# A change to a kernel

A Trainium2 kernel in raw Bass. Each change is traced through the code before it is run; then its result is given, and at the end why.

## The inputs

The reference program's inputs, by name, type and shape:

~~~text
L0_attn_x: float32 [16, 512, 256]
L0_attn_w_qkv: float32 [768, 256]
L0_attn_b_qkv: float32 [768]
L0_attn_w_proj: float32 [256, 256]
L0_attn_b_proj: float32 [256]
L0_attn_pos_independent: float32 [64, 2]
L0_ffn_kernel: bfloat16 [256, 256]
L0_ffn_input_scale: float32 [1]
L0_ffn_kernel_scale: float32 [1]
L0_ffn_bias: bfloat16 [256]
~~~

## The kernel

This version passes the check below. Parts that the changes do not touch are left out, as marked.

~~~python
from contextlib import ExitStack
import numpy as np
import concourse.bass as bass
from concourse import mybir
P = 128
B, T, C = 16, 512, 256
H, HD = 16, 16
TT = T // P
CT = C // P
G = 4
HU = H // G
BASE = 2500
EPS = 1e-5
K_SCORE = 112
K_ALL = 114
SLOTS = 11
CHUNKS = 6
WJ = [T - P * j for j in range(TT)]
SLOT_PLAN = [(0, h, 1) for h in range(4)] + [(1, h, 1) for h in range(4)] + [(2, 0, 2), (2, 2, 2), (3, 0, 4)]
LAST_SLOT = [3, 7, 9, 10]
CHUNK_PLAN = [(3, 0, 2, 1), (3, 2, 2, 1), (2, 0, 2, 1), (2, 2, 2, 1), (1, 0, 4, 2), (0, 0, 4, 4)]
V_AT = [(0, 1), (0, 3)]
T_AT = [(0, 5), (0, 7)]
QK_AT = [(0, 10), (1, 1), (1, 5), (1, 7)]
# ... lines 25 to 30 stand in the diff
E4_OVER = float(np.finfo(np.float32).max / np.float32(464.0))
F32 = mybir.dt.float32
F32R = mybir.dt.float32r
BF16 = mybir.dt.bfloat16
I32 = mybir.dt.int32
ALU = mybir.AluOpType
ACT = mybir.ActivationFunctionType
AX_X = mybir.AxisListType.X
def position_tables():
    dim = C // 2
    freqs = (1.0 / BASE ** (np.arange(dim, dtype=np.float64) / dim))[: dim - C // 4].astype(np.float32)
    angle = np.arange(T, dtype=np.float64)[None, :] * freqs.astype(np.float64)[:, None]
    c, s = np.cos(angle).reshape(8, 8, T), np.sin(angle).reshape(8, 8, T)
    q = np.concatenate([c, s], axis=1).reshape(P, T)
    k = np.concatenate([c - s, c + s], axis=1).reshape(P, T)
    return q.astype(np.float32), k.astype(np.float32)
def build(nc, x, w_qkv, b_qkv, w_proj, b_proj, pos, ffn_w, s_in, s_k, ffn_b, feat_q, feat_k, out):
    with ExitStack() as ctx:
# ... lines 49 to 52 left out
        def sem(name):
            return ctx.enter_context(nc.semaphore(name))
        STK = sb("stacks", [P, G, 2, HU, T], F32R)
        PROBS = sb("probs", [P, HU * sum(WJ)], F32)
        PJ = [PROBS[:, HU * sum(WJ[:j]):HU * sum(WJ[:j + 1])].rearrange("p (h n) -> p h n", h=HU) for j in range(TT)]
        X = sb("x_ring", [P, 4, TT, C], F32)
        XN = sb("xn", [P, TT, C], F32)
        XH = sb("xnT_hi", [P, CT, T], F32R)
        XL = sb("xnT_lo", [P, CT, T], F32R)
        QKP = sb("qk_parts", [P, 2, 4, 2, T], F32R)
        VA = sb("v_ones", [P, TT, H, 2, HD], F32)
        OT = sb("out_T", [P, 2, T], F32)
        AS = sb("attn", [P, 2, CT, T], F32)
        DEN = sb("denominators", [P, T // 8], F32)
        RDEN = sb("denominators_inv", [P, T // 8], F32)
        AH = sb("attn_hi", [P, CT, T], F32R)
        AL = sb("attn_lo", [P, CT, T], F32R)
        XB = sb("xnT_bf16", [P, CT, T], BF16)
        QZ = sb("quant_work", [P, 2, CT, T], F32)
        QT, QM = QZ[:, 0], QZ[:, 1]
        QE = XN[:, :, :].rearrange("p t c -> p (t c)").rearrange("p (a n) -> p a n", n=T)
        XQ = sb("xq", [P, CT, T], BF16)
        Y1 = XB[:, :, :].rearrange("p a n -> p (a n)").rearrange("p (t c) -> p t c", c=C)
        MX = sb("neg_max", [P, 2, HU, TT], F32)
        MP = sb("neg_max_parts", [P, 2, 2, HU * TT], F32)
        MTS = sb("neg_max_T", [2 * HU * TT, 2, P], F32R)
        ST6 = sb("bn_six", [P, TT, 6], F32)
        MV = sb("mean_var", [P, TT, 2], F32)
        VE = sb("var_eps", [P, TT], F32)
        RSTD = sb("rstd", [P, TT], F32)
        NH = sb("neg_half", [P, TT], F32)
# ... lines 84 to 86 left out
        PL = sb("w_projT_lo", [P, CT, C], F32R)
        KQ = sb("ffn_w_q", [P, CT, C], BF16)
        IDF = sb("ident_f32", [P, P], F32)
        IDB = sb("ident_bf16", [P, P], BF16)
        CMT = sb("causal_mask_T", [P, P], BF16)
        BQ = sb("b_qk", [P, 4], F32)
        BV = sb("b_v", [P, C], F32)
        BP = sb("b_proj", [P, C], F32)
        BF = sb("b_ffn", [P, C], BF16)
        SC = sb("ffn_scales", [P, 5], F32)
        POS = sb("pos_col", [P, 1], F32)
        RB = QE
        slabs = PROBS[:, :].rearrange("p (s n) -> p s n", n=T)
        w_raw = slabs[:, 0:3, :].rearrange("p s n -> p (s n)").rearrange("p (m c) -> p m c", c=C)
        wp_raw = AS[:, 0, 0, :].rearrange("p (b c) -> p b c", c=C)
# ... lines 102 to 109 stand in the diff
        PVB = ps("pv", [P, 512])
        MB = ps("misc", [P, 512])
        w_loaded = sem("weights_loaded")
        small_loaded = sem("small_inputs_loaded")
        consts_made = sem("constants_made")
        ident_steps = sem("identity_steps")
        feat_raw = sem("features_loaded_raw")
        setup_T = sem("setup_transposed")
        setup_hi = sem("setup_hi_written")
# ... lines 119 to 125 stand in the diff
        mv_done = sem("mean_var_done")
        ve_done = sem("var_eps_done")
        rstd_done = sem("rstd_done")
        xn_ready = sem("xn_ready")
        t_ready = sem("xnT_in_psum")
        xb_ready = sem("xnT_bf16_written")
        xh_ready = sem("xnT_hi_written")
        xl_ready = sem("xnT_lo_written")
        qk_ready = sem("qk_in_psum")
        qh_ready = sem("qk_hi_written")
        ql_ready = sem("qk_lo_written")
        qh_copied = sem("qk_hi_copied")
        ql_copied = sem("qk_lo_copied")
        stack_loaded = [sem(f"stack{g}_loaded") for g in range(G)]
        max_loaded = [sem(f"max{g}_in_stack") for g in range(G)]
# ... lines 141 to 156 left out
        div_done = sem("attn_divided")
# ... lines 158 to 163 left out
        qk_magic = sem("quant_guard_done")
# ... lines 165 to 173 left out
        pj_ready = sem("proj_in_psum")
# ... lines 175 to 179 left out
        def wait_alone(eng, always, *pairs):
            held = [(s, v if isinstance(v, int) else eng.compute_val(v)) for s, v in pairs]
            eng.wait_ge(*always)
            for s, v in held:
                eng.wait_ge(s, v)
        recips = nc.dram_tensor("recips", (H, T), F32, kind="Internal").ap()
        def attn_row(b):
            return AS[:, bass.ds(b % 2, 1), :, :].rearrange("p o a n -> p (o a) n")
        def x_slot(b):
            return X[:, bass.ds(b % 4, 1), :, :].rearrange("p o t c -> p (o t) c")
        block = ctx.enter_context(nc.Block())
        @block.sync
        def _(sp):
            def load_x(b):
                sp.dma_start(x_slot(b), x[bass.ds(b, 1), :, :].rearrange("o (t p) c -> p (o t) c", p=P)) \
                    .then_inc(x_loaded, 16)
            def load_stack(b, g):
                for h in range(HU):
                    r = 64 * (g % 2) + HD * h
                    for a in range(2):
                        sp.dma_start(STK[0:64, g, a, h, :].bitcast(F32),
                                     QKP[r:r + HD, g // 2, :, a, :].bitcast(F32)).then_inc(stack_loaded[g], 16)
            def load_max(b, g):
                sp.wait_ge(mts_ready, 4 * b + g + 1)
                sp.dma_start(STK[K_SCORE:K_ALL, g, 0, :, :].rearrange("p h n -> p (h n)").bitcast(F32),
                             MTS[:, g % 2, :].bitcast(F32)).then_inc(max_loaded[g], 16)
            def regroup(b, g, early):
# ... lines 207 to 210 left out
                for i in range(HU):
                    r = 64 * (g % 2) + HD * i
                    sp.dma_start(attn_row(b)[r:r + HD, g // 2, :],
                                 OT[32 * i:32 * i + HD, g % 2, :]).then_inc(ot_stored[g % 2], 16)
                sp.dma_start(DEN[32 * g:32 * g + 32, :], OT[HD:P:32, g % 2, :]).then_inc(den_loaded[g % 2], 16)
# ... lines 216 to 218 left out
            def spread_recips(b, last):
                if not last:
                    wait_alone(sp, (w_loaded, 16), (rc_stored, 16 * (b + 1)), (t_ready, 2 * (b + 3)))
                else:
                    sp.wait_ge(rc_stored, 16 * (b + 1))
                    sp.wait_ge(qm_done, B)
                    sp.wait_ge(div_done, b)
                for ct in range(CT):
                    src = recips[8 * ct:8 * ct + 8, :].unsqueeze(1).broadcast_to([8, HD, T])
                    sp.dma_start(RB[:, ct, :], src).then_inc(rb_loaded, 16)
            sp.sem_inc(out_stored, 16)
            sp.sem_inc(rb_loaded, 32)
            load_x(0)
            sp.dma_start(w_raw, w_qkv.rearrange("(m p) c -> p m c", p=P)).then_inc(w_loaded, 16)
            sp.dma_start(BQ[:, :], b_qkv[0:2 * C].rearrange("(m p) -> p m", p=P),
                         allow_slow_non_contiguous=True).then_inc(small_loaded, 16)
            sp.dma_start(SC[:, 0:1], s_in.partition_broadcast(P)).then_inc(small_loaded, 16)
            sp.dma_start(SC[:, 1:2], s_k.partition_broadcast(P)).then_inc(small_loaded, 16)
            sp.dma_start(BV[:, :], b_qkv[2 * C:3 * C].partition_broadcast(P)).then_inc(small_loaded, 16)
            sp.dma_start(BP[:, :], b_proj.partition_broadcast(P)).then_inc(small_loaded, 16)
            sp.dma_start(BF[:, :], ffn_b.partition_broadcast(P)).then_inc(small_loaded, 16)
            sp.dma_start(wp_raw, w_proj.rearrange("(m p) c -> p m c", p=P)).then_inc(small_loaded, 16)
# ... lines 241 to 267 stand in the diff
                    sp.wait_ge(st_ready, 44 * b)
                load_stack(b, 3)
                load_max(b, 1)
                if not first:
                    regroup(b - 1, 3, False)
                load_max(b, 2)
                regroup(b, 0, first)
                if not last:
                    wait_alone(sp, (w_loaded, 16), (st_ready, 44 * b + 11),
                               (qh_copied, 4 * (b + 1) + 2), (ql_copied, 4 * (b + 1) + 2))
                    load_stack(b + 1, 0)
                if not first:
                    store_recips(b - 1)
                    spread_recips(b - 1, last)
                if not last:
                    sp.wait_ge(st_ready, 44 * b + 22)
                    load_stack(b + 1, 1)
                load_max(b, 3)
                regroup(b, 1, first)
                if not last:
                    wait_alone(sp, (w_loaded, 16), (st_ready, 44 * b + 33),
                               (qh_copied, 4 * (b + 1) + 4), (ql_copied, 4 * (b + 1) + 4))
                    load_stack(b + 1, 2)
                    load_max(b + 1, 0)
                regroup(b, 2, first)
                if not first:
                    sp.wait_ge(out_ready, 2 * (b + 1))
                    sp.dma_start(out[bass.ds(b - 1, 1), :, :].rearrange("o (t p) c -> p (o t) c", p=P),
                                 x_slot(b + 3)).then_inc(out_stored, 16)
# ... lines 297 to 305 left out
            sp.dma_start(out[B - 1:B, :, :].rearrange("o (t p) c -> p (o t) c", p=P), x_slot(B - 1)) \
# ... lines 307 to 309 left out
        def _(pe):
# ... lines 311 to 322 left out
            def job_T(b, ct):
                if ct == 0:
                    pe.wait_ge(xn_ready, b + 1)
                misc((xl_ready, 2 * b + ct + 1))
                for t in range(TT):
                    last = nc.tensor.transpose(MB[:, P * t:P * t + P], XN[:, t, P * ct:P * ct + P], IDF[:, :])
                last.then_inc(t_ready, 1)
            def job_QK(b, m):
# ... lines 331 to 334 left out
                split3(MB[:, :], (lambda ct: WH[:, ct, col:col + P], lambda ct: WL[:, ct, col:col + P]),
                       (lambda ct: XH[:, ct, :], lambda ct: XL[:, ct, :]), T).then_inc(qk_ready, 1)
# ... lines 337 to 346 left out
            def job_PJ(b, i):
# ... lines 348 to 350 left out
                by_tokens(i, AH, AL, lambda ct: PH[:, ct, :], lambda ct: PL[:, ct, :]).then_inc(pj_ready, 1)
            def job_FF(b, i):
                if i == 0:
                    pe.wait_ge(xq_ready, b + 1)
                    pe.wait_ge(kq_made, 1)
                misc((y1_ready, 2 * b + i + 1))
                for t in (2 * i, 2 * i + 1):
                    for ct in range(CT):
                        last = mm(MB[:, C * (t % 2):C * (t % 2) + C], XQ[:, ct, P * t:P * t + P], KQ[:, ct, :],
                                  start=(ct == 0), stop=(ct == CT - 1))
                last.then_inc(ff_ready, 1)
            def job_MT(b, g):
                pe.wait_ge(mp_ready, 4 * b + g + 1)
                misc((mts_ready, 4 * b + g + 1))
                nc.tensor.transpose(MB[0:2 * HU * TT, 0:P], MP[:, g % 2, :, :].rearrange("p a b -> p (a b)"),
                                    IDF[:, :]).then_inc(mt_ready, 1)
            def scores(b, g, c, early=False):
# ... lines 368 to 373 stand in the diff
                buf = SB_[c % 2]
                for i in range(nh):
                    h, o = h0 + i, w * (i % per)
                    mm(buf[:, i // per, o:o + w], STK[0:K_SCORE, g, 0, h, P * qt:P * qt + P],
                       STK[0:K_SCORE, g, 1, h, 0:w], start=True, stop=False)
                    last = mm(buf[:, i // per, o + w - P:o + w], CMT[:, :], IDB[:, :], start=False, stop=True)
                last.then_inc(s_ready, 1)
            def scores_T(b, g, k, first):
                j, h0, nh = SLOT_PLAN[k]
                w = WJ[j]
                if k == 0:
                    pe.wait_ge(max_loaded[g], 16 * (b + 1))
                if not (first and g == 0 and k < 2):
                    pe.wait_ge(exp_done, 44 * b + 11 * g + k - 1)
                bank = STB[(11 * g + k) % 2]
                for i in range(nh):
                    h = h0 + i
                    last = mm(bank[:, w * i:w * i + w], STK[0:K_ALL, g, 1, h, P * j:P * j + P],
                              STK[0:K_ALL, g, 0, h, P * j:T], start=True, stop=True)
                last.then_inc(st_ready, 1)
            def pv(b, g, j, first):
                pe.wait_ge(mask_done, 16 * b + 4 * g + j + 1)
                if j == 0:
                    if g == 0:
                        pe.wait_ge(va_ready, 2 * (b + 1))
                    if not (first and g == 0):
                        pe.wait_ge(ot_ready, 4 * b + g)
                for i in range(HU):
                    last = mm(PVB[32 * i:32 * i + 32, P * j:T],
                              VA[:, j, HU * g + i, :, :].rearrange("p a d -> p (a d)"),
                              PJ[j][:, i, :], start=(j == 0), stop=(j == TT - 1))
                last.then_inc(pv_done, 1)
            pe.sem_inc(pj_ready, 2)
            pe.wait_ge(ident_steps, 3)
            pe.wait_ge(w_loaded, 16)
            for n in range(4):
                ct, half = n // 2, n % 2
                for m in range(3):
                    last = nc.tensor.transpose(SB_[n // 2][:, n % 2, P * m:P * m + P],
                                               w_raw[:, 3 * half + m, P * ct:P * ct + P], IDF[:, :])
                last.then_inc(setup_T, 1)
            pe.wait_ge(small_loaded, 16 * 8)
            for ct in range(CT):
                for m in range(2):
                    last = nc.tensor.transpose(STB[ct][:, P * m:P * m + P], wp_raw[:, m, P * ct:P * ct + P], IDF[:, :])
                last.then_inc(setup_T, 1)
            for ct in range(CT):
                job_T(0, ct)
# ... lines 422 to 428 stand in the diff
            job_MT(0, 0)
            for c in range(CHUNKS):
                scores(0, 1, c, True)
            def body(b, first, last):
                if not first:
                    bank_read[0] = last_job(b)
                for g in range(G):
                    nb, ng = (b, g + 2) if g < 2 else (b + 1, g - 2)
                    ahead = not (last and g >= 2)
                    for k in range(SLOTS):
                        scores_T(b, g, k, first)
# ... lines 440 to 447 stand in the diff
                            job_MT(*((b, g + 1) if g < 3 else (b + 1, 0)))
                        if (g, k) in T_AT and not last:
                            job_T(b + 1, T_AT.index((g, k)))
                        if (g, k) in QK_AT and not last:
                            job_QK(b + 1, QK_AT.index((g, k)))
                        if (g, k) in FF_AT:
# ... lines 454 to 463 stand in the diff
            with pe.Fori(1, B - 1) as b:
                last_job = lambda b: ((out_ready, 2 * b),)
                body(b, False, False)
            body(B - 1, False, True)
            for j in (2, 3):
                pv(B - 1, 3, j, False)
            for i in range(2):
                job_PJ(B - 1, i)
        @block.scalar
        def _(act):
            A = nc.scalar.activation
            act.dma_start(fq_raw, feat_q).then_inc(feat_raw, 16)
            act.dma_start(fk_raw, feat_k).then_inc(feat_raw, 16)
            act.dma_start(POS[:, :], pos.rearrange("a b -> (a b)").rearrange("(p o) -> p o", o=1)) \
# ... lines 478 to 482 left out
            def QK_evac(b, m, first):
                act.wait_ge(qk_ready, 4 * b + m + 1)
                if not first:
                    for g in ((0, 1) if m < 2 else (2, 3)):
                        act.wait_ge(stack_loaded[g], 128 * b)
                bias = [0, 2, 1, 3][m]
                A(qk_part(m, 0, 0), MB[:, :], ACT.Identity, bias=BQ[:, bias:bias + 1]).then_inc(qh_ready, 1)
                act.wait_ge(qh_ready, 4 * b + m + 1)
                A(qk_part(m, 0, 1), qk_part(m, 0, 0).bitcast(F32), ACT.Copy).then_inc(qh_copied, 1)
            for n in range(4):
                ct, half = n // 2, n % 2
                act.wait_ge(setup_T, n + 1)
                src = SB_[n // 2][:, n % 2, 0:3 * P]
                if half == 0:
                    A(WH[:, ct, 0:C], src[:, 0:C], ACT.Copy, scale=HD ** -0.5)
                    A(WH[:, ct, C:3 * P], src[:, C:3 * P], ACT.Copy).then_inc(setup_hi, 1)
                else:
                    A(WH[:, ct, 3 * P:3 * C], src, ACT.Copy).then_inc(setup_hi, 1)
# ... lines 501 to 515 stand in the diff
                act.wait_ge(pv_done, 16 * b + 4 * g + 4)
                if not skip_wait:
                    act.wait_ge(ot_stored[g % 2], 64 * (2 * b + g // 2))
                    act.wait_ge(den_loaded[g % 2], 16 * (2 * b + g // 2))
                A(OT[:, g % 2, :], PVB[:, :], ACT.Copy).then_inc(ot_ready, 1)
            def body(b, first, last):
                for g in range(G):
                    for k in range(SLOTS):
                        j, h0, nh = SLOT_PLAN[k]
                        act.wait_ge(st_ready, 44 * b + 11 * g + k + 1)
                        if k in (0, 4, 8, 10) and not (first and g == 0):
                            act.wait_ge(pv_done, 16 * b + 4 * g + j - 3)
                        A(PJ[j][:, h0:h0 + nh, :], STB[(11 * g + k) % 2][:, 0:nh * WJ[j]]
# ... lines 529 to 535 stand in the diff
                            if i == 0 and not first:
                                act.wait_ge(xy_ready, b)
                            T_evac(b + 1, i)
                        if (g, k) in QK_AT and not last:
                            QK_evac(b + 1, QK_AT.index((g, k)), False)
                        if (g, k) in FF_AT:
                            i = FF_AT.index((g, k))
                            act.wait_ge(ff_ready, 2 * b + i + 1)
                            if i == 0 and not last:
                                act.wait_ge(qz_done, b + 2)
                            A(Y1[:, 2 * i:2 * i + 2, :], MB[:, :].rearrange("p (t c) -> p t c", c=C),
                              ACT.Identity, scale=SC[:, 3:4]).then_inc(y1_ready, 1)
            body(0, True, False)
            with act.Fori(1, B - 1) as b:
                body(b, False, False)
            body(B - 1, False, True)
            out_T(B - 1, 3, False)
        @block.vector
        def _(dve):
            V = nc.vector
            def stats(b):
                dve.wait_ge(x_loaded, 16 * (b + 1))
# ... lines 558 to 564 stand in the diff
            def normalise(b):
                dve.wait_ge(rstd_done, b + 1)
                dve.wait_ge(t_ready, 2 * b)
                dve.wait_ge(qm_done, b)
                for t in range(TT):
                    ins = V.tensor_scalar(XN[:, t, :], x_slot(b)[:, t, :], MV[:, t, 0:1], RSTD[:, t:t + 1],
                                          ALU.subtract, ALU.mult)
                ins.then_inc(xn_ready, 1)
            def T_lo(b, ct):
                dve.wait_ge(xh_ready, 2 * b + ct + 1)
                V.tensor_tensor(XL[:, ct, :], MB[:, :], XH[:, ct, :].bitcast(F32), ALU.subtract) \
                    .then_inc(xl_ready, 1)
            def QK_lo(b, m):
                bias = [0, 2, 1, 3][m]
                dve.wait_ge(qh_ready, 4 * b + m + 1)
                V.scalar_tensor_tensor(out=qk_part(m, 1, 0), in0=MB[:, :], scalar=BQ[:, bias:bias + 1],
                                       in1=qk_part(m, 0, 0).bitcast(F32), op0=ALU.add, op1=ALU.subtract) \
                    .then_inc(ql_ready, 1)
                dve.wait_ge(ql_ready, 4 * b + m + 1)
                V.tensor_copy(qk_part(m, 1, 1), qk_part(m, 1, 0).bitcast(F32)).then_inc(ql_copied, 1)
            def chunk_max(b, g, c):
                qt, h0, nh, per = CHUNK_PLAN[c]
                w = P * (qt + 1)
                buf = SB_[c % 2]
                src = (buf[:, :, 0:w] if per == 1 else buf[:, :, :].rearrange("p b (h w) -> p (b h) w", w=w)
                       if per == 2 else buf[:, 0, :].rearrange("p (h w) -> p h w", w=w))
                dve.wait_ge(s_ready, 24 * b + 6 * g + c + 1)
                V.tensor_reduce(MX[:, g % 2, h0:h0 + nh, qt], src, AX_X, ALU.max, negate=True) \
                    .then_inc(max_done, 1)
            def max_parts(b, g):
                p = g % 2
                mx = MX[:, p, :, :].rearrange("p h t -> p (h t)")
                dve.wait_ge(max_done, 24 * b + 6 * g + 6)
                V.tensor_copy(MP[:, p, 0, :].bitcast(F32R), mx).then_inc(mh_done, 1)
                dve.wait_ge(mh_done, 4 * b + g + 1)
                V.tensor_tensor(MP[:, p, 1, :], mx, MP[:, p, 0, :], ALU.subtract).then_inc(mp_ready, 1)
            def max_T(b, g):
                dve.wait_ge(mt_ready, 4 * b + g + 1)
                V.tensor_copy(MTS[:, g % 2, :], MB[0:2 * HU * TT, 0:P]).then_inc(mts_ready, 1)
            def v_evac(b, i, first):
                dve.wait_ge(v_ready, 2 * b + i + 1)
                if i == 0 and not first:
                    dve.wait_ge(pv_done, 16 * b)
                V.tensor_tensor(VA[:, 2 * i:2 * i + 2, :, 0, :],
                                MB[:, :].rearrange("p (t h d) -> p t h d", h=H, d=HD),
                                BV[:, :].rearrange("p (h d) -> p h d", d=HD).unsqueeze(1).broadcast_to([P, 2, H, HD]),
                                ALU.add).then_inc(va_ready, 1)
            def invert(b):
                for i in range(2):
                    dve.wait_ge(den_loaded[i], 32 * (b + 1))
                V.reciprocal(RDEN[:, :], DEN[:, :]).then_inc(rc_ready, 1)
            def divide(b):
                dve.wait_ge(rb_loaded, 32 * (b + 2))
# ... lines 618 to 624 stand in the diff
                dve.wait_ge(xy_ready, b + 1)
                xs = x_slot(b + 4)[:, 2 * i:2 * i + 2, :]
                V.tensor_tensor(xs, MB[:, :].rearrange("p (t c) -> p t c", c=C), xs, ALU.add) \
                    .then_inc(out_ready, 1)
            def quant_magic(b):
# ... lines 630 to 636 stand in the diff
                V.scalar_tensor_tensor(out=QM, in0=QE, scalar=E4_LEAST, in1=QM, op0=ALU.max, op1=ALU.mult) \
                    .then_inc(qm_done, 1)
            step = [0]
            def then(ins):
                step[0] += 1
# ... lines 642 to 661 stand in the diff
                dve.wait_ge(setup_hi, n + 1)
                if half == 0:
                    V.scalar_tensor_tensor(out=WL[:, ct, 0:C], in0=src[:, 0:C], scalar=HD ** -0.5,
                                           in1=WH[:, ct, 0:C].bitcast(F32), op0=ALU.mult, op1=ALU.subtract)
                    V.tensor_tensor(WL[:, ct, C:3 * P], src[:, C:3 * P], WH[:, ct, C:3 * P].bitcast(F32),
                                    ALU.subtract).then_inc(setup_lo, 1)
                else:
                    V.tensor_tensor(WL[:, ct, 3 * P:3 * C], src, WH[:, ct, 3 * P:3 * C].bitcast(F32),
                                    ALU.subtract).then_inc(setup_lo, 1)
            for ct in range(CT):
# ... lines 672 to 688 stand in the diff
            then(V.tensor_scalar(km, kt, E4_OVER, None, ALU.mult))
            then(V.tensor_scalar(km, km, 0.0, E4_MAGIC, ALU.mult, ALU.add))
            then(V.tensor_scalar(ke.bitcast(I32), kt.bitcast(I32), 0x7F800000, None, ALU.bitwise_and))
            then(V.scalar_tensor_tensor(out=km, in0=ke, scalar=E4_LEAST, in1=km, op0=ALU.max, op1=ALU.mult))
            then(V.tensor_tensor(kt, kt, km, ALU.add))
            V.tensor_tensor(KQ[:, :, :].rearrange("p a c -> p (a c)"), kt, km, ALU.subtract).then_inc(kq_made, 1)
            for c in range(CHUNKS):
# ... lines 696 to 706 stand in the diff
                    nb, ng = (b, g + 2) if g < 2 else (b + 1, g - 2)
                    ahead = not (last and g >= 2)
                    for k in range(SLOTS):
                        if k % 2 == 0 and ahead:
                            chunk_max(nb, ng, k // 2)
                        if (g, k) in V_AT:
                            v_evac(b, V_AT.index((g, k)), first)
                        if k == MT_AT[g] and not (last and g == 3):
                            max_T(*((b, g + 1) if g < 3 else (b + 1, 0)))
                        if (g, k) in T_AT and not last:
                            T_lo(b + 1, T_AT.index((g, k)))
                        if (g, k) in QK_AT and not last:
# ... lines 719 to 733 stand in the diff
            body(0, True, False, True)
            with dve.Fori(1, B - 2) as b:
                body(b, False, False, True)
            body(B - 2, False, False, False)
            body(B - 1, False, True, False)
            invert(B - 1)
            divide(B - 1)
            for i in range(2):
                result(B - 1, i)
        @block.gpsimd
        def _(pool):
            GP = nc.gpsimd
            def rstd(b):
                pool.wait_ge(ve_done, b + 1)
                GP.tensor_tensor(RSTD[:, :], VE[:, :], NH[:, :], ALU.pow).then_inc(rstd_done, 1)
            def quant_scale(b):
                wait_alone(pool, (ident_steps, 3), (xb_ready, 2 * (b + 1)))
                GP.tensor_scalar(QT, XB[:, :, :], SC[:, 2:3], 1.0, ALU.mult, ALU.mult).then_inc(qt_done, 1)
                GP.tensor_scalar(QM, XB[:, :, :], SC[:, 2:3], E4_OVER, ALU.mult, ALU.mult).then_inc(qz_done, 1)
                wait_alone(pool, (ident_steps, 3), (qz_done, b + 1))
                GP.tensor_scalar(QM, QM, 0.0, E4_MAGIC, ALU.mult, ALU.add).then_inc(qk_magic, 1)
            def quant_round(b):
                pool.wait_ge(qm_done, b + 1)
                GP.tensor_tensor(QT, QT, QM, ALU.add).then_inc(qr_done, 1)
            def quant_write(b):
                pool.wait_ge(qr_done, b + 1)
                pool.wait_ge(ff_ready, 2 * b)
                GP.tensor_tensor(XQ[:, :, :], QT, QM, ALU.subtract).then_inc(xq_ready, 1)
            def mask(b, g, j):
                wait_alone(pool, (ident_steps, 3), (exp_done, 44 * b + 11 * g + LAST_SLOT[j] + 1))
                d = PJ[j][:, :, 0:P]
                GP.affine_select(out=d, in_=d, compare_op=ALU.is_ge, fill=0.0, base=0,
                                 pattern=[[0, HU], [1, P]], channel_multiplier=-1).then_inc(mask_done, 1)
            def ffn_bias(b):
                pool.wait_ge(y1_ready, 2 * (b + 1))
                GP.tensor_tensor(Y1[:, :, :], Y1[:, :, :], BF[:, :].unsqueeze(1).broadcast_to([P, TT, C]),
                                 ALU.add).then_inc(y2_ready, 1)
            def add_ffn(b):
                pool.wait_ge(y2_ready, b + 1)
                pool.wait_ge(xp_ready, b + 1)
                xs = x_slot(b + 4)
                GP.tensor_tensor(xs, xs, Y1[:, :, :], ALU.add).then_inc(xy_ready, 1)
            def add_bias(b):
                pool.wait_ge(xn_ready, b + 1)
                xs = x_slot(b)
                GP.tensor_tensor(xs, xs, BP[:, :].unsqueeze(1).broadcast_to([P, TT, C]), ALU.add) \
                    .then_inc(xp_ready, 1)
            def attn_parts(b):
                pool.wait_ge(ah_ready, b + 1)
                GP.tensor_tensor(AL[:, :, :], attn_row(b), AH[:, :, :].bitcast(F32), ALU.subtract) \
                    .then_inc(al_ready, 1)
            pool.sem_inc(al_ready, 1)
            GP.memset(IDF[:, :], 0.0).then_inc(ident_steps, 1)
            pool.wait_ge(ident_steps, 1)
            GP.affine_select(out=IDF[:, :], in_=IDF[:, :], compare_op=ALU.not_equal, fill=1.0, base=0,
                             pattern=[[-1, P]], channel_multiplier=1).then_inc(ident_steps, 2)
            GP.memset(IDB[:, :], 0.0).then_inc(consts_made, 1)
            GP.memset(CMT[:, :], 0.0).then_inc(consts_made, 1)
            pool.wait_ge(consts_made, 2)
            GP.affine_select(out=IDB[:, :], in_=IDB[:, :], compare_op=ALU.not_equal, fill=1.0, base=0,
                             pattern=[[-1, P]], channel_multiplier=1).then_inc(consts_made, 1)
# ... lines 795 to 802 stand in the diff
            quant_round(0)
            quant_write(0)
            rstd(1)
            def body(b, first, last, more):
                for g in range(G):
                    if g == 0 and not first:
                        ffn_bias(b - 1)
                        add_ffn(b - 1)
                    if g == 1 and not last:
                        quant_scale(b + 1)
                    if g == 3 and not last:
                        quant_round(b + 1)
                    if g == 3 and more:
                        rstd(b + 2)
                    mask(b, g, 0)
                    if g == 1:
                        add_bias(b)
                    if g == 2 and not first:
                        attn_parts(b - 1)
                    if g == 3 and not last:
                        quant_write(b + 1)
# ... lines 824 to 836 left out
def kernel(**inputs):
# ... lines 838 to 850 left out
    args.append(nc.dram_tensor("out", (B, T, C), F32, kind="ExternalOutput").ap())
# ... lines 852 to 854 left out
~~~

## The check

Each version is built for the chip and then run in the instruction-level simulator with its race detector on. The run must end, and the outputs must be finite and agree with the reference within bounds. A version can fail by a data race, a semaphore race, a deadlock, NaN or inf, wrong values, a read of memory that it has not written, or a refusal by the build. The simulator fills memory that was never written with NaN and refuses most reads of bytes that still belong to an earlier tile. The race detector takes semaphore waits and drains, with what follows from them, as order. Queue order serves between TensorE's matmuls and transposes, except in the row-tile case below; on another engine it does not order a compute instruction's write after an earlier compute instruction's read, whatever the distance. It also counts as data races, when nothing orders them, two engines on one PSUM bank and 32-partition quadrant, reads included; two matmuls from different row tiles of one tiling mode into one bank and quadrant; and two Pool instructions in which different Q7 cores both read or both write the same 16 partitions, the cores being counted from each operand's start partition. A wait on an engine's compute instruction covers its earlier compute instructions. Most reads of SBUF or PSUM bytes last written under another tensor's name are refused, padding included.

## Change 1, to the kernel above

~~~diff
--- before.py
+++ after.py
@@ -25,6 +25,9 @@
 FF_AT = [(2, 5), (2, 7)]
 PJ_AT = [(3, 5), (3, 7)]
 MT_AT = [4, 3, 3, 3]
+INVERT_AT, DIVIDE_AT, STATS_AT, MAGIC_AT, NORM_AT = (1, 1), (2, 2), (2, 6), (2, 8), (3, 9)
+PV_AT = [7, 9, 0, 1]
+OUT_AT = 2
 MASKED = -1.0e30
 E4_LEAST = 2.0 ** -6
 E4_MAGIC = 1.5 * 2.0 ** 20
@@ -102,8 +105,7 @@
         fq_raw, fk_raw = AS[:, 1, 0, :], AS[:, 1, 1, :]
         kern_raw = XQ[:, 0, :].rearrange("p (a c) -> p a c", c=C)
         x_tail = X[:, 2:4, :, :].rearrange("p s t c -> p (s t c)")[:, 0:3 * T]
-        fq_parts = [slabs[:, 3:6, :].bitcast(F32R),
-                    QZ[:, :, :, :].rearrange("p a b n -> p (a b) n")[:, 0:3, :].bitcast(F32R)]
+        fq_parts = slabs[:, 3:6, :].bitcast(F32R)
         fk_parts = [slabs[:, 6:9, :].bitcast(F32R), x_tail.rearrange("p (r n) -> p r n", n=T).bitcast(F32R)]
         SB_ = [ps("score_a", [P, 2, 512]), ps("score_b", [P, 2, 512])]
         STB = [ps("scoreT_a", [P, 512]), ps("scoreT_b", [P, 512])]
@@ -119,7 +121,8 @@
         setup_lo = sem("setup_lo_written")
         setup_step = sem("setup_vector_steps")
         feat_parts = sem("feature_parts_made")
-        feat_loaded = sem("features_in_stacks")
+        ones_made = sem("ones_in_stacks")
+        feat_loaded = [sem(f"features{g}_in_stacks") for g in range(G)]
         kq_made = sem("ffn_weights_quantised")
         x_loaded = sem("x_loaded")
         bn_done = sem("bn_stats_done")
@@ -241,27 +244,36 @@
             sp.dma_start(kern_raw, ffn_w.rearrange("(m p) c -> p m c", p=P)).then_inc(small_loaded, 16)
             sp.wait_ge(x_loaded, 16)
             load_x(1)
+            def load_features(g):
+                for h in range(HU * g, HU * g + HU):
+                    r = 16 * (h % 8)
+                    if g < 2:
+                        sp.dma_start(STK[64:K_SCORE, g, 0, h % HU, :].bitcast(F32),
+                                     fq_parts[r:r + 16, :, :].bitcast(F32)).then_inc(feat_loaded[g], 16)
+                    sp.dma_start(STK[64:K_SCORE, g, 1, h % HU, :].bitcast(F32),
+                                 fk_parts[h // 8][r:r + 16, :, :].bitcast(F32)).then_inc(feat_loaded[g], 16)
+            sp.wait_ge(ones_made, 2)
+            sp.wait_ge(feat_parts, 2)
+            load_features(0)
+            load_features(1)
+            sp.wait_ge(qh_copied, 2)
+            sp.wait_ge(ql_copied, 2)
+            load_stack(0, 0)
+            load_stack(0, 1)
             sp.wait_ge(feat_parts, 4)
-            for g in range(G):
-                sp.dma_start(STK[K_SCORE:K_ALL, g, 1, :, :].bitcast(F32),
-                             fq_parts[1][0:2, 0:1, :].bitcast(F32).broadcast_to([2, HU, T])) \
-                    .then_inc(feat_loaded, 16)
-            for h in range(H):
-                r = 16 * (h % 8)
-                sp.dma_start(STK[64:K_SCORE, h // HU, 0, h % HU, :].bitcast(F32),
-                             fq_parts[h // 8][r:r + 16, :, :].bitcast(F32)) \
-                    .then_inc(feat_loaded, 16)
-            for g in range(3):
-                sp.wait_ge(qh_copied, 2 if g < 2 else 4)
-                sp.wait_ge(ql_copied, 2 if g < 2 else 4)
-                load_stack(0, g)
+            load_features(2)
             load_max(0, 0)
+            sp.wait_ge(qh_copied, 4)
+            sp.wait_ge(ql_copied, 4)
+            load_stack(0, 2)
+            load_features(3)
             def body(b, first, last, load):
                 if load:
                     if not first:
                         sp.wait_ge(out_stored, 16 * b)
                     else:
-                        sp.wait_ge(feat_loaded, 16 * (2 * H + G))
+                        for g in (2, 3):
+                            sp.wait_ge(feat_loaded[g], 16 * HU)
                     sp.wait_ge(x_loaded, 16 * (b + 2))
                     load_x(b + 2)
                 if not first:
@@ -368,6 +380,8 @@
                 qt, h0, nh, per = CHUNK_PLAN[c]
                 w = P * (qt + 1)
                 if c == 0:
+                    if isinstance(b, int) and b == 0:
+                        pe.wait_ge(feat_loaded[g], 16 * (2 * HU if g < 2 else HU))
                     pe.wait_ge(stack_loaded[g], 128 * (b + 1))
                 if not (early and g == 0 and c < 2):
                     pe.wait_ge(max_done, 24 * b + 6 * g + c - 1)
@@ -422,7 +436,6 @@
             pe.wait_ge(setup_lo, 6)
             for m in range(4):
                 job_QK(0, m)
-            pe.wait_ge(feat_loaded, 16 * (2 * H + G))
             pe.wait_ge(consts_made, 6)
             for c in range(CHUNKS):
                 scores(0, 0, c, True)
@@ -440,8 +453,8 @@
                         if k % 2 == 0 and ahead:
                             scores(nb, ng, k // 2)
                         pb, pg = (b, g - 1) if g else (b - 1, 3)
-                        if k < 2 and not (first and g == 0):
-                            pv(pb, pg, 2 + k, False)
+                        if k in PV_AT[2:] and not (first and g == 0):
+                            pv(pb, pg, PV_AT.index(k), False)
                         if (g, k) in V_AT:
                             job_V(b, V_AT.index((g, k)))
                         if k == MT_AT[g] and not (last and g == 3):
@@ -454,10 +467,8 @@
                             job_FF(b, FF_AT.index((g, k)))
                         if (g, k) in PJ_AT and not first:
                             job_PJ(b - 1, PJ_AT.index((g, k)))
-                        if k == 7:
-                            pv(b, g, 0, first)
-                        if k == 9:
-                            pv(b, g, 1, first)
+                        if k in PV_AT[:2]:
+                            pv(b, g, PV_AT.index(k), first)
             body(0, True, False)
             for read, value in bank_read[0]:
                 pe.wait_ge(read, value)
@@ -501,15 +512,9 @@
             for ct in range(CT):
                 act.wait_ge(setup_T, 5 + ct)
                 A(PH[:, ct, :], STB[ct][:, 0:C], ACT.Copy).then_inc(setup_hi, 1)
-            act.wait_ge(feat_parts, 4)
-            for h in range(H):
-                r = 16 * (h % 8)
-                act.dma_start(STK[64:K_SCORE, h // HU, 1, h % HU, :].bitcast(F32),
-                              fk_parts[h // 8][r:r + 16, :, :].bitcast(F32)) \
-                    .then_inc(feat_loaded, 16)
             for ct in range(CT):
                 T_evac(0, ct)
-            act.wait_ge(setup_step, 3)
+            act.wait_ge(setup_step, 6)
             for m in range(4):
                 QK_evac(0, m, True)
             def out_T(b, g, skip_wait):
@@ -529,7 +534,7 @@
                           .rearrange("p (h n) -> p h n", h=nh), ACT.Exp).then_inc(exp_done, 1)
                         pb, pg = (b, g - 1) if g else (b - 1, 3)
                         if not (first and g == 0):
-                            if k == 2:
+                            if k == OUT_AT:
                                 out_T(pb, pg, first and pg < 2)
                         if (g, k) in T_AT and not last:
                             i = T_AT.index((g, k))
@@ -558,7 +563,7 @@
                 for t in range(TT):
                     V.bn_stats(ST6[:, t, :], x_slot(b)[:, t, :]).then_inc(bn_done, 1)
                 for t in range(TT):
-                    wait_alone(dve, (small_loaded, 16 * 8), (bn_done, 4 * b + t + 1))
+                    wait_alone(dve, (x_loaded, 16), (bn_done, 4 * b + t + 1))
                     V.bn_aggr(MV[:, t, :], ST6[:, t, :]).then_inc(mv_done, 1)
                 dve.wait_ge(mv_done, 4 * b + 4)
                 V.tensor_scalar(VE[:, :], MV[:, :, 1], EPS, None, ALU.add).then_inc(ve_done, 1)
@@ -618,7 +623,7 @@
                 for i in range(2):
                     dve.wait_ge(ot_stored[i], 128 * (b + 1))
                 V.tensor_tensor(attn_row(b), attn_row(b), RB, ALU.mult).then_inc(div_done, 1)
-                wait_alone(dve, (small_loaded, 16 * 8), (pj_ready, 2 * (b + 1)), (div_done, b + 1))
+                wait_alone(dve, (x_loaded, 16), (pj_ready, 2 * (b + 1)), (div_done, b + 1))
                 V.tensor_scalar(AH[:, :, :], attn_row(b), 1.0, None, ALU.mult).then_inc(ah_ready, 1)
             def result(b, i):
                 dve.wait_ge(pj_ready, 2 * b + i + 3)
@@ -630,7 +635,7 @@
                 if isinstance(b, int) and b < 2:
                     dve.wait_ge(qk_magic, b + 1)
                 else:
-                    wait_alone(dve, (small_loaded, 16 * 8), (qk_magic, b + 1), (div_done, b - 1))
+                    wait_alone(dve, (x_loaded, 16), (qk_magic, b + 1), (div_done, b - 1))
                 V.tensor_scalar(QE.bitcast(I32), QT.bitcast(I32), 0x7F800000, None, ALU.bitwise_and) \
                     .then_inc(qe_done, 1)
                 dve.wait_ge(qe_done, b + 1)
@@ -642,20 +647,24 @@
                 ins.then_inc(setup_step, 1)
                 dve.wait_ge(setup_step, step[0])
             dve.sem_inc(out_ready, 2)
-            dve.wait_ge(small_loaded, 16 * 8)
-            then(V.tensor_scalar(BQ[:, 0:2], BQ[:, 0:2], HD ** -0.5, None, ALU.mult))
-            V.reciprocal(SC[:, 4:5], SC[:, 1:2])
-            then(V.reciprocal(SC[:, 2:3], SC[:, 0:1]))
-            then(V.tensor_tensor(SC[:, 3:4], SC[:, 0:1], SC[:, 1:2], ALU.mult))
+            V.memset(STK[96:P, 0:2, 1, :, :].bitcast(F32), 1.0).then_inc(ones_made, 1)
+            stats(0)
             dve.wait_ge(feat_raw, 48)
-            V.memset(fq_parts[1][:, 0:2, :].bitcast(F32), 1.0)
-            V.memset(fq_parts[1][:, 2:3, :].bitcast(F32), 0.0).then_inc(feat_parts, 1)
-            for raw, parts, order in ((fq_raw, fq_parts[0], (0, 1, 2)), (fk_raw, fk_parts[0], (0, 2, 1)),
-                                      (POS[:, 0:1].broadcast_to([P, T]), fk_parts[1], (0, 2, 1))):
+            for raw, parts, order in ((fq_raw, fq_parts, (0, 1, 2)), (fk_raw, fk_parts[0], (0, 2, 1))):
                 V.tensor_copy(parts[:, order[1], :], raw)
                 then(V.tensor_copy(parts[:, order[0], :], raw))
                 V.tensor_tensor(parts[:, order[2], :], raw, parts[:, order[0], :].bitcast(F32), ALU.subtract) \
                     .then_inc(feat_parts, 1)
+            dve.wait_ge(rstd_done, 1)
+            for t in range(TT):
+                ins = V.tensor_scalar(XN[:, t, :], x_slot(0)[:, t, :], MV[:, t, 0:1], RSTD[:, t:t + 1],
+                                      ALU.subtract, ALU.mult)
+            ins.then_inc(xn_ready, 1)
+            dve.wait_ge(small_loaded, 16 * 8)
+            then(V.tensor_scalar(BQ[:, 0:2], BQ[:, 0:2], HD ** -0.5, None, ALU.mult))
+            then(V.reciprocal(SC[:, 4:5], SC[:, 1:2]))
+            then(V.reciprocal(SC[:, 2:3], SC[:, 0:1]))
+            then(V.tensor_tensor(SC[:, 3:4], SC[:, 0:1], SC[:, 1:2], ALU.mult))
             for n in range(4):
                 ct, half = n // 2, n % 2
                 src = SB_[n // 2][:, n % 2, 0:3 * P]
@@ -672,17 +681,17 @@
                 dve.wait_ge(setup_hi, 5 + ct)
                 V.tensor_tensor(PL[:, ct, :], STB[ct][:, 0:C], PH[:, ct, :].bitcast(F32), ALU.subtract) \
                     .then_inc(setup_lo, 1)
-            stats(0)
-            dve.wait_ge(rstd_done, 1)
-            for t in range(TT):
-                ins = V.tensor_scalar(XN[:, t, :], x_slot(0)[:, t, :], MV[:, t, 0:1], RSTD[:, t:t + 1],
-                                      ALU.subtract, ALU.mult)
-            ins.then_inc(xn_ready, 1)
             for ct in range(CT):
                 T_lo(0, ct)
-            for m in range(4):
+            for m in (0, 1):
                 QK_lo(0, m)
-            dve.wait_ge(feat_loaded, 16 * (2 * H + G))
+            pos_rows = POS[:, 0:1].broadcast_to([P, T])
+            V.memset(fk_parts[1][:, 2, :].bitcast(F32), 0.0).then_inc(feat_parts, 1)
+            then(V.tensor_copy(fk_parts[1][:, 0, :], pos_rows))
+            V.tensor_tensor(fk_parts[1][:, 1, :], pos_rows, fk_parts[1][:, 0, :].bitcast(F32), ALU.subtract) \
+                .then_inc(feat_parts, 1)
+            for m in (2, 3):
+                QK_lo(0, m)
             kt, ke, km = QZ[:, 0, 0, :], QZ[:, 0, 1, :], QZ[:, 1, 0, :]
             kr = XQ[:, 0, :]
             then(V.tensor_scalar(kt, kr, SC[:, 4:5], None, ALU.mult))
@@ -696,11 +705,11 @@
                 chunk_max(0, 0, c)
             max_parts(0, 0)
             max_T(0, 0)
+            stats(1)
             for c in range(CHUNKS):
                 chunk_max(0, 1, c)
             max_parts(0, 1)
             quant_magic(0)
-            stats(1)
             normalise(1)
             def body(b, first, last, more):
                 for g in range(G):
@@ -719,15 +728,15 @@
                             QK_lo(b + 1, QK_AT.index((g, k)))
                         if (g, k) in PJ_AT and not first:
                             result(b - 1, PJ_AT.index((g, k)))
-                        if (g, k) == (1, 1) and not first:
+                        if (g, k) == INVERT_AT and not first:
                             invert(b - 1)
-                        if (g, k) == (2, 2) and not first:
+                        if (g, k) == DIVIDE_AT and not first:
                             divide(b - 1)
-                        if (g, k) == (2, 6) and more:
+                        if (g, k) == STATS_AT and more:
                             stats(b + 2)
-                        if (g, k) == (2, 8) and not last:
+                        if (g, k) == MAGIC_AT and not last:
                             quant_magic(b + 1)
-                        if (g, k) == (3, 9) and more:
+                        if (g, k) == NORM_AT and more:
                             normalise(b + 2)
                     if ahead:
                         max_parts(nb, ng)
@@ -795,8 +804,10 @@
             GP.affine_select(out=CMT[:, :], in_=CMT[:, :], compare_op=ALU.is_ge, fill=MASKED, base=0,
                              pattern=[[1, P]], channel_multiplier=-1).then_inc(consts_made, 1)
             GP.memset(NH[:, :], -0.5).then_inc(consts_made, 1)
+            GP.memset(STK[96:P, 2:4, 1, :, :].bitcast(F32), 1.0)
             pool.wait_ge(consts_made, 5)
             rstd(0)
+            GP.memset(STK[64:P, 2:4, 0, :, :].bitcast(F32), 1.0).then_inc(ones_made, 1)
             GP.memset(VA[:, :, :, 1, :].rearrange("p t h d -> p (t h) d"), 1.0).then_inc(consts_made, 1)
             pool.wait_ge(kq_made, 1)
             quant_scale(0)
~~~

### Trace

1. Hunks in order.
- Constants `INVERT_AT` to `OUT_AT`: names for old literals.
- `fq_parts`: only `slabs[:, 3:6]`; the `QZ` alias goes.
- Semaphores: new `ones_made`; `feat_loaded` becomes one per group.
- SP setup: `load_features(g)`, new order; the ones-row DMAs go; the first `load_x(2)` waits on `feat_loaded[2]` and `feat_loaded[3]`.
- `scores`: waits `feat_loaded[g]` for integer `b == 0`; the global PE wait goes.
- `pv` slots come from `PV_AT`.
- ACT: feature DMAs and the `feat_parts` wait go; `setup_step` wait 3 becomes 6; `OUT_AT`.
- DVE: three `wait_alone` anchors become `x_loaded`.
- DVE setup: memset of `STK[96:P, 0:2, 1]`; `stats(0)` and the first normalise move up; scales move down; position parts move after `QK_lo(0, 1)`; the `feat_loaded` wait goes; `stats(1)` moves up.
- Pool: memsets of `STK[96:P, 2:4, 1]` and `STK[64:P, 2:4, 0]`.

2. Constants. `PV_AT[2:]` is [0, 1] with indices 2, 3; k=7 gives 0 and k=9 gives 1. The rest equal the old literals, so the steady schedule is unchanged.

3. Counts.
- `feat_loaded[g]`: for g<2, 2·4 DMAs give 128 = `16 * 2 * HU`; for g≥2, 4 DMAs give 64 = `16 * HU`. Every wait is on the final total, so no mix of partial increments meets it early.
- `ones_made`: DVE 1, Pool 1, SP waits 2, the total.
- `feat_parts`: all from DVE: fq 1, fk 2, memset 3, subtract 4. The waits are 2 and 4.
- `setup_step`: loop copies 1, 2; BQ scale 3; SC steps 4, 5, 6. ACT waits 6, covering BQ. `small_loaded` has 8 DMAs, matching `16 * 8`.
- `scores` calls with b=0: setup g=0, 1, and `body(0)` with `nb = b` for groups 2, 3. All are Python integers and get the wait.

4. Contents of `STK` rows 64 to 113.
- a=1: ones in rows 96 to 127 from the memsets, then feature DMAs overwrite 64 to 111. Rows 112, 113 keep 1.0. SP waits `ones_made` 2 before any feature DMA; the unsignalled Pool memset precedes the signalling one, which covers it.
- a=0, g≥2: the old source had parts 1, 1, 0, spread as 16×3 into 48 rows. The new content is 1, 1, 1. The key side was hi, lo, hi (order (0, 2, 1): part 1 the residual), giving hi+lo. It is now hi, lo, 0, also hi+lo. Values agree.
- `load_max` writes rows 112, 113 of a=0 after the same `ones_made` wait in SP order.
- Memset starts 96 and 64 are quadrant starts in SBUF, written through an F32 view. Both Pool memsets cover different `a`, hence different bytes.

5. Do two Pool memsets trip the Q7 core rule? Cores count from each operand's start partition. `GP.memset(NH[:, :])` writes partitions 96 to 111 with core 6. The next instruction, `GP.memset(STK[96:P, 2:4, 1, :, :]...)`, starts at 96, so core 0 writes partitions 96 to 111. It carries no increment and no wait stands before it. Its predecessors, the `affine_select` on IDB and CMT and the NH memset, are all full-height writes. The only prior wait is `consts_made` 2, which covers none of them. `pool.wait_ge(consts_made, 5)` comes after the new memset and does not cover it. The rule as stated speaks of "the same 16 partitions", not the same bytes, so different cores write one 16-partition group unordered. The Trainium skill, GPSIMD Engine Reference, states that consecutive Pool instructions are no barrier between Q7 cores, since each core starts the next instruction when its own share ends.

6. The following neighbours repeat the pattern. `rstd(0)` waits only `ve_done`, a DVE count, then core 6 writes RSTD partitions 96 to 111, unordered against the memset of step 5. `GP.memset(STK[64:P, 2:4, 0...` writes partitions 64 to 79 with core 0 and 96 to 111 with core 2; `rstd(0)` wrote those with cores 4 and 6, and the earlier STK memset wrote 96 to 111 with core 0. No Pool wait on `rstd_done` or `ones_made` lies between. The VA memset follows directly with the native mapping. The printed Pool code of the passing version uses only full-height operands starting at partition 0, so it never met this rule. The conflict stands on every schedule.

7. Moved normalise. `XN` is written after `rstd_done` 1, which follows `ve_done` and `mv_done`. PE reaches `job_T(0, 0)` after the setup transposes; ACT `T_evac` has no feature wait left and none is needed. The body of `T_evac` is left out.

8. `x_tail` is `X` slots 2 and part of 3. DVE writes it, `load_features(2)` and `(3)` read it after `feat_parts` 4, and `load_x(2)` waits 64 on both semaphores. Closed. The memset of part 2 and the copies touch disjoint parts; the subtract follows `then`.

9. Removed DVE wait on `feat_loaded`: it guarded `QZ`, which no DMA reads now. `kr` needs `small_loaded`, still waited earlier.

10. Reuse of `slabs[3:9]` by the exp into `PJ`. The first exp waits `st_ready` 1. PE has by then passed `scores(0, 0)` and `scores(0, 1)`, with `feat_loaded[0]` and `[1]` at 128. Only those groups read the slabs (`h // 8 == 0`). Closed through PE. `fq_raw` in `AS[:, 1]` is read by DVE long before batch 1 regroups.

11. Deadlock in setup?
- `ones_made` 2 needs `rstd(0)`, which needs `stats(0)`, needing only `x_loaded` 16; SP issues `load_x(0)` first.
- `feat_parts` 4 follows `QK_lo(0, 1)`, independent of later SP work.
- `load_max(0, 0)` waits `mts_ready` 1, needing `feat_loaded[0]` and `stack_loaded[0]`, both issued earlier, and `QK_lo(0, 3)`, which needs no stack in the first batch.
- `stats(1)` needs `x_loaded` 32, from `load_x(1)`. Pool runs `rstd(1)` after `quant_write(0)`, which needs `quant_magic(0)`, placed before `normalise(1)`. No cycle.
- `stats(1)` rewrites MV and VE: DVE waited `rstd_done` 1, and `xh_ready` follows from `xn_ready`, ordering the old reads.

12. The anchor `(x_loaded, 16)`: SP waits `x_loaded` 16 before `load_x(1)`, so 16 is met only by the first load. DVE has already waited that value in `stats(0)`. No ambiguity arises.

13. Weighing. Counts, values, buffer reuse and progress close. The open fault is the pair of offset Pool memsets into `STK`, which shift the core-to-partition mapping with no wait against neighbouring Pool writes. It occurs at the start of setup, ahead of anything else. If the detector demands overlapping bytes, the version would pass; by the rule as worded, a data race is forecast.

Verdict before the run: it fails with a data race (chance of passing: 22 in 100).

### Result

The version failed with a data race.

~~~text
RaceCondition: Serialization hazard (Pool instruction with Q7 core 6 writing SBUF partitions 96-111 then Pool instruction with Q7 core 0 writing SBUF partitions 96-111): the earlier instruction is Pool instruction #12 and engine Pool is only synchronized with Pool instructions through #9 when the current instruction issues; two Q7 cores both reading, or both writing, the same 16 SBUF partitions at the same time can corrupt data and hang the Pool engine (seen on trn2 hardware). Make the Pool engine wait for the earlier instruction's completion before it issues the current one.
Earlier instruction:
I-3757 :  PL Memset out=[dt.float32@neg_half_set:[[4, 128], [1, 4]]] mode=Const constant=3204448256  update:S[constants_made]++1
Current instruction:
I-3758 :  PL Memset out=[dt.float32@stacks_set+1583104:[[16384, 32], [4096, 2], [1, 2048]]] mode=Const constant=1065353216 
~~~

## Trying a fix

Step 5 found it: I-3757, the `neg_half` memset, and I-3758, the `STK[96:P, 2:4, 1]` memset, are the message's cores 6 and 0 on partitions 96-111. Starting both new Pool memsets at partition 0 restores native mapping, covering step 6's neighbours without waits; DMAs refill rows 0 to 63.

~~~diff
--- before.py
+++ after.py
@@ -805,8 +805,8 @@
                              pattern=[[1, P]], channel_multiplier=-1).then_inc(consts_made, 1)
             GP.memset(NH[:, :], -0.5).then_inc(consts_made, 1)
-            GP.memset(STK[96:P, 2:4, 1, :, :].bitcast(F32), 1.0)
+            GP.memset(STK[:, 2:4, 1, :, :].bitcast(F32), 1.0)
             pool.wait_ge(consts_made, 5)
             rstd(0)
-            GP.memset(STK[64:P, 2:4, 0, :, :].bitcast(F32), 1.0).then_inc(ones_made, 1)
+            GP.memset(STK[:, 2:4, 0, :, :].bitcast(F32), 1.0).then_inc(ones_made, 1)
             GP.memset(VA[:, :, :, 1, :].rearrange("p t h d -> p (t h) d"), 1.0).then_inc(consts_made, 1)
             pool.wait_ge(kq_made, 1)
~~~

Every printed Pool operand then starts at partition 0, so each core keeps its own 16 partitions. The wider memsets also touch rows 0 to 95, but SP waits for `ones_made` 2 before any load into `STK`, and `load_stack` and `load_features` overwrite those rows where needed. No count or allocation changes. The remaining risk is a second fault in the reordered setup that this early race hid. Chance of passing: 82 in 100.

The patched version passed the check.

The pass confirms that two native-mapped memsets need no added wait. The patch cures the fault and keeps both memsets, their place and the count of `ones_made`; it gives up only their narrow range, since the DMAs rewrite the extra rows. Both lines changed together, so the second was not tested alone, and the patched version was not run on a chip. No other printed Pool operand starts off partition 0.

## Why change 1 failed

The deciding rule comes from the check and the message: two Pool instructions in which different Q7 cores both write, or both read, the same 16 partitions need a completion wait or an explicit drain between them, even in different tensors. In the original kernel the printed Pool setup operands all start at partition 0, so each core kept its own partitions and neighbouring writes needed no wait under this rule. The message reports corruption and hangs on trn2; this kernel was not run on a chip.

The trace in hindsight. Step 5 decided it. One remark in it is inexact: `consts_made` 2 is the last wait before the memset, not the only one, since `pool.wait_ge(ident_steps, 1)` stands earlier; that wait does not cover the `NH` memset either, so the conclusion holds. The result settles the doubt of step 13: overlapping bytes are not required, since the pair writes `neg_half` and `stacks`. The further pairs of step 6 were not reached by the first run; in the patched version they share the native mapping. Step 7 rested on the left-out `T_evac`, and step 11 on the left-out `qk_part`, `misc` and head of `job_QK`.

To carry over. When a change adds a Pool instruction whose operand starts at a partition other than 0, work out which Q7 core takes each group of 16 partitions, counted from that start. Where different cores write the same 16 partitions in it and in an earlier or later Pool instruction, or read them in both, check that a completion wait or an explicit drain stands between the two, even where the tensors differ. Where the neighbouring operands start at partition 0, starting this one there too removes the need, provided the extra rows are free to be written.
